# Split-precision K and V projections of the context in the attention stage, with context loads moved one batch earlier

A Trainium2 kernel in raw Bass, reviewed for correctness before it was run.

## The reference

~~~python
import numpy as np
import jax
import jax.numpy as jnp
def _softmax(x, axis=-1):
    return jax.nn.softmax(x, axis=axis)
def _gelu(x):
    return jax.nn.gelu(x, approximate=True)
def _silu(x):
    return jax.nn.silu(x)
def _sigmoid(x):
    return jax.nn.sigmoid(x)
def _layernorm(x, axis=-1, eps=1e-05):
    m = jnp.mean(x, axis=axis, keepdims=True)
    v = jnp.var(x, axis=axis, keepdims=True)
    return (x - m) / jnp.sqrt(v + eps)
def _scatter_add(tgt, idx, src, axis=0):
    return tgt.at[idx].add(src)
def _segment_sum(src, seg, n):
    return jax.ops.segment_sum(src, seg, n)
kernel_name = 'mk_flamingo_gated_d1_seqx_r4_aeed24'
def setup_inputs(seed: int=0):
    np.random.seed(seed)
    _w = jnp.asarray
    def _rec_inputs():
        import jax
        import jax.numpy as jnp
        _rk = jax.random.key(seed)
        x = -0.0002928 + 1 * jax.random.normal(jax.random.fold_in(_rk, 1), (16, 256, 256), jnp.float32)
        _lenS = 256 - jax.random.randint(jax.random.fold_in(_rk, 7), (16,), 0, max(1, 256 // 4) + 1, jnp.int32)
        _lenS2 = 256 - jax.random.randint(jax.random.fold_in(_rk, 8), (16,), 0, max(1, 256 // 4) + 1, jnp.int32)
        _ctx_1024P = jax.random.normal(jax.random.fold_in(_rk, 11), (16, 16, 256), jnp.float32)
        _ctx_1024c = jax.random.dirichlet(jax.random.fold_in(_rk, 511), 0.3 * jnp.ones((16,), jnp.float32), (16, 256))
        _ctx_1024t = jnp.einsum('bsk,bkd->bsd', _ctx_1024c, _ctx_1024P)
        _ctx_1024t = _ctx_1024t * jax.lax.rsqrt(jnp.mean(jnp.square(_ctx_1024t)) + 1e-12) * 0.953939
        ctx_1024 = -1.39393e-06 + 0.999914 * (_ctx_1024t + 0.3 * jax.random.normal(jax.random.fold_in(_rk, 611), (16, 256, 256), jnp.float32))
        _g = jax.random.normal(jax.random.fold_in(_rk, 9001), (2, 1), jnp.float32)
        _g = jnp.sign(_g) * jnp.maximum(jnp.abs(_g), 1.0) + (_g == 0) * 1.0
        g_xattn = _g[0]
        g_ffn = _g[1]
        return (x, ctx_1024, g_xattn, g_ffn)
    x, ctx_1024, g_xattn, g_ffn = _rec_inputs()
    def _L0_xattn_setup():
        import jax, jax.numpy as jnp
        import numpy as np
        D_MODEL = 256
        N_HEADS = 16
        D_K = D_MODEL // N_HEADS
        key = jax.random.key(seed)
        ks = jax.random.split(key, 11)
        B, S = (2, 512)
        scale = 0.02
        inp = {'q': jax.random.normal(ks[0], (B, S, D_MODEL), jnp.float32), 'k': jax.random.normal(ks[1], (B, S, D_MODEL), jnp.float32), 'v': jax.random.normal(ks[2], (B, S, D_MODEL), jnp.float32), 'w_q': jax.random.normal(ks[3], (D_MODEL, D_MODEL), jnp.float32) * scale, 'b_q': jnp.zeros((D_MODEL,), jnp.float32), 'w_k': jax.random.normal(ks[4], (D_MODEL, D_MODEL), jnp.float32) * scale, 'b_k': jnp.zeros((D_MODEL,), jnp.float32), 'w_v': jax.random.normal(ks[5], (D_MODEL, D_MODEL), jnp.float32) * scale, 'b_v': jnp.zeros((D_MODEL,), jnp.float32), 'w_o': jax.random.normal(ks[6], (D_MODEL, D_MODEL), jnp.float32) * scale, 'b_o': jnp.zeros((D_MODEL,), jnp.float32)}
        return inp
    _L0_xattn_all = _L0_xattn_setup()
    _L0_xattn_in = {k: v for k, v in _L0_xattn_all.items() if k in ('w_q', 'b_q', 'w_k', 'b_k', 'w_v', 'b_v', 'w_o', 'b_o')}
    del _L0_xattn_all
    def _L0_ffn_setup():
        import jax, jax.numpy as jnp
        import numpy as np
        E, K = (8, 2)
        key = jax.random.key(seed)
        ks = jax.random.split(key, 5)
        B, S, H, I = (2, 256, 256, 1024)
        scale_h = 1.0 / np.sqrt(H)
        scale_i = 1.0 / np.sqrt(I)
        return {'hidden_states': jax.random.normal(ks[0], (B, S, H), jnp.float32), 'conf_w': jax.random.normal(ks[1], (E, H), jnp.float32) * 0.1 * scale_h, 'conf_b': jnp.zeros((E,), jnp.float32), 'gate_w': jax.random.normal(ks[2], (E, I, H), jnp.float32) * scale_h, 'up_w': jax.random.normal(ks[3], (E, I, H), jnp.float32) * scale_h, 'down_w': jax.random.normal(ks[4], (E, H, I), jnp.float32) * scale_i, 'wealth': jnp.ones((E,), jnp.float32)}
    _L0_ffn_all = _L0_ffn_setup()
    _L0_ffn_in = {k: v for k, v in _L0_ffn_all.items() if k in ('conf_w', 'conf_b', 'gate_w', 'up_w', 'down_w', 'wealth')}
    del _L0_ffn_all
    return {'x': x, 'ctx_1024': ctx_1024, 'g_xattn': g_xattn, 'g_ffn': g_ffn, 'L0_xattn_w_q': _L0_xattn_in['w_q'], 'L0_xattn_b_q': _L0_xattn_in['b_q'], 'L0_xattn_w_k': _L0_xattn_in['w_k'], 'L0_xattn_b_k': _L0_xattn_in['b_k'], 'L0_xattn_w_v': _L0_xattn_in['w_v'], 'L0_xattn_b_v': _L0_xattn_in['b_v'], 'L0_xattn_w_o': _L0_xattn_in['w_o'], 'L0_xattn_b_o': _L0_xattn_in['b_o'], 'L0_ffn_conf_w': _L0_ffn_in['conf_w'], 'L0_ffn_conf_b': _L0_ffn_in['conf_b'], 'L0_ffn_gate_w': _L0_ffn_in['gate_w'], 'L0_ffn_up_w': _L0_ffn_in['up_w'], 'L0_ffn_down_w': _L0_ffn_in['down_w'], 'L0_ffn_wealth': _L0_ffn_in['wealth']}
def reference(x, ctx_1024, g_xattn, g_ffn, L0_xattn_w_q, L0_xattn_b_q, L0_xattn_w_k, L0_xattn_b_k, L0_xattn_w_v, L0_xattn_b_v, L0_xattn_w_o, L0_xattn_b_o, L0_ffn_conf_w, L0_ffn_conf_b, L0_ffn_gate_w, L0_ffn_up_w, L0_ffn_down_w, L0_ffn_wealth):
    import jax
    import jax.numpy as jnp
    def _L0_xattn_ref(q, k, v, w_q, b_q, w_k, b_k, w_v, b_v, w_o, b_o):
        import jax, jax.numpy as jnp
        import numpy as np
        D_MODEL = 256
        N_HEADS = 16
        D_K = D_MODEL // N_HEADS
        B, S, _ = q.shape
        def proj(x, w, b):
            return (x @ w.T + b).reshape(B, S, N_HEADS, D_K).transpose(0, 2, 1, 3)
        qh = proj(q, w_q, b_q)
        kh = proj(k, w_k, b_k)
        vh = proj(v, w_v, b_v)
        scores = jnp.einsum('bhqd,bhkd->bhqk', qh, kh) / jnp.sqrt(jnp.asarray(D_K, jnp.float32))
        attn = jax.nn.softmax(scores, axis=-1)
        out = jnp.einsum('bhqk,bhkd->bhqd', attn, vh)
        out = out.transpose(0, 2, 1, 3).reshape(B, S, D_MODEL)
        return out @ w_o.T + b_o
    def _L0_ffn_ref(hidden_states, conf_w, conf_b, gate_w, up_w, down_w, wealth):
        import jax, jax.numpy as jnp
        import numpy as np
        E, K = (8, 2)
        x = hidden_states
        confidences = jax.nn.sigmoid(jnp.einsum('bsh,eh->bse', x, conf_w) + conf_b)
        bids = confidences * wealth
        top_bids, selected_experts = jax.lax.top_k(bids, K)
        sorted_bids = -jnp.sort(-bids, axis=-1)
        payments = jnp.broadcast_to(sorted_bids[..., K:K + 1], top_bids.shape)
        routing_weights = jax.nn.softmax(top_bids, axis=-1)
        combine = jnp.sum(jax.nn.one_hot(selected_experts, E, dtype=x.dtype) * routing_weights[..., None], axis=2)
        def ffn(gw, uw, dw):
            g = jnp.einsum('bsh,ih->bsi', x, gw)
            u = jnp.einsum('bsh,ih->bsi', x, uw)
            return jnp.einsum('bsi,hi->bsh', jax.nn.silu(g) * u, dw)
        expert_out = jax.vmap(ffn)(gate_w, up_w, down_w)
        output = jnp.einsum('ebsh,bse->bsh', expert_out, combine)
        return output
    x = x + jnp.tanh(g_xattn[0]) * _L0_xattn_ref(_layernorm(x, axis=-1), ctx_1024, ctx_1024, L0_xattn_w_q, L0_xattn_b_q, L0_xattn_w_k, L0_xattn_b_k, L0_xattn_w_v, L0_xattn_b_v, L0_xattn_w_o, L0_xattn_b_o)
    x = x + jnp.tanh(g_ffn[0]) * _L0_ffn_ref(_layernorm(x, axis=-1), L0_ffn_conf_w, L0_ffn_conf_b, L0_ffn_gate_w, L0_ffn_up_w, L0_ffn_down_w, L0_ffn_wealth)
    return x
_drawn_inputs = setup_inputs
def setup_inputs(seed=0):
    import zlib
    import numpy as np
    out = dict(_drawn_inputs(seed))
    spreads = {'L0_xattn_b_q': (0.0, 0.8),
     'L0_xattn_b_k': (0.0, 0.8),
     'L0_xattn_b_v': (0.0, 0.1),
     'L0_xattn_b_o': (0.0, 0.1),
     'L0_ffn_conf_b': (0.0, 0.1),
     'L0_ffn_wealth': (1.0, 0.2)}
    factors = {'L0_xattn_w_q': 7.883, 'L0_xattn_w_k': 8.0}
    for name, (base, spread) in spreads.items():
        noise = np.random.default_rng([zlib.crc32(name.encode()), seed]).standard_normal(out[name].shape)
        drawn = base * np.exp(spread * noise) if base else spread * noise
        out[name] = jnp.asarray(drawn.astype(out[name].dtype))
    for name, factor in factors.items():
        out[name] = (out[name] * factor).astype(out[name].dtype)
    return out
~~~

## The kernel before

This version passed the check below.

Parts that the change does not touch are left out, as marked.

~~~python
import concourse.bass as bass
from concourse import mybir
from contextlib import ExitStack
BATCHES, SEQ, D = 16, 256, 256
HEADS, DK = 16, 16
EXPERTS, INNER = 8, 1024
P = 128
TOKENS = BATCHES * SEQ
HC = D // P
QT = SEQ // P
SLOT = 32
GROUPS = HEADS * SLOT // P
HPG = P // SLOT
STACK = 64
HPP = P // STACK
HPAIRS = HEADS // HPP
SHIFT = 3 * DK
TILE = 256
TT = TILE // P
FIRST = P
REGION = TOKENS + TILE
STAGES = 3
EARLY = 2
KNOWN = 13
ROW = 272
COMB = D
TOKCOL = D + EXPERTS
NFIRST, NCONST = 6, 13
BLOCKS = P // DK // HPP
MISC = 3
IC = INNER // P
PAIRS = IC // 2
WCOLS = 3 * HC * INNER
EPS = 1e-5
FAR = -3.0e38
# ... lines 36 to 38 left out
ALU = mybir.AluOpType
ACT = mybir.ActivationFunctionType
AX = mybir.AxisListType
def build_program(nc, x, ctxT, wq, wk, wv, wo, bq, bk, bv, bo, confT, conf_b, wealth, g_attn, g_ffn,
                  gate_T, up_T, down_T, ident, tri, expert_row, expert_no, token_no, ones_at, pick_rows, pad_rows, out):
    disp = nc.dram_tensor("dispatched", [EXPERTS * REGION, ROW], fp32, kind="Internal").ap()
    with ExitStack() as keep:
        def sb(stack, name, shape, dt=fp32):
            return stack.enter_context(nc.sbuf_tensor(name, shape, dt))
        def sem(name):
            return keep.enter_context(nc.semaphore(name))
# ... lines 50 to 70 left out
        @block.sync
        def _(sp):
            experts[0](sp, *attention[0](sp))
        @block.tensor
# ... lines 75 to 94 left out
def attention_stage(nc, sb_in, sem, load_third, stage, disp, out, x, ctxT, wq, wk, wv, wo,
                    bq, bk, bv, bo, confT, conf_b, wealth, g_attn, g_ffn, ident, tri,
                    expert_row, expert_no, token_no, ones_at, pick_rows, pad_rows, idn, pads, s_padded, counts, tiles):
    with ExitStack() as own:
# ... lines 99 to 103 left out
        wv_s = sb("wv_s", [P, HC, D])
        xn = sb("xn", [P, QT, D])
        xT = sb("xT", [P, HC, SEQ])
        dense = {what: sb(f"{what}_dense", [P, HC, SEQ]) for what in "QK"}
        x_all = sb("x_all", [P, BATCHES, QT, D])
        high = {what: sb(f"{what}_high", [P, HC, SEQ], f32r) for what in "QK"}
        rest = {what: sb(f"{what}_rest", [P, HC, SEQ], f32r) for what in "QK"}
        picks = {what: sb(f"picks_{what}", [P, QT, P], f32r) for what in ("Q high", "Q rest", "K high", "K rest")}
        q = [sb(f"queries{i}", [P, HPAIRS, SEQ], f32r) for i in range(2)]
        k = [sb(f"keys{i}", [P, HPAIRS, SEQ], f32r) for i in range(2)]
        probs = [sb(f"probs{i}", [P, HPG, QT, SEQ]) for i in range(2)]
        wo_s = sb("wo_s", [P, HC, D])
        bq_s = sb("bq_s", [P, HC])
        bk_s = sb("bk_s", [P, HC])
        bv_s = sb("bv_s", [P, D])
        bo_s = sb("bo_s", [P, D])
        conf_s = sb("conf_s", [P, HC, EXPERTS])
        cb_s = sb("cb_s", [P, QT, EXPERTS])
        wealth_s = sb("wealth_s", [P, QT, EXPERTS])
        eoff = sb("eoff", [P, QT, EXPERTS])
        eno = sb("eno", [P, QT, EXPERTS])
        tok = sb("tok", [P, BATCHES * QT], i32)
        tri_s = sb("tri_s", [P, P])
        before = sb("before", [P, P], f32r)
        ones = sb("ones", [P, P], f32r)
# ... lines 129 to 169 left out
        extra = sb("extra", [1, EARLY])
        posf = sb("posf", [P, 2, QT])
        posi = sb("posi", [P, 2, QT], i32)
        scores = own.enter_context(nc.psum_tensor("scores", [P, HPP * QT, SEQ], fp32))
        maxps = own.enter_context(nc.psum_tensor("maxps", [P, 2, QT, SEQ], fp32))
        pv = own.enter_context(nc.psum_tensor("pv", [P, 512], fp32))
        misc = own.enter_context(nc.psum_tensor("misc", [P, MISC, 2, 256], fp32))
        names = """x_loaded x_rest_loaded ctx_loaded consts_loaded pads_loaded pads_stored consts_made constants_ready
            misc_written ln_stats ln_chain ln_scaled ln_done ln2_chain ln2_stats ln2_scaled
            ln2_done bias_added q_split k_split high_chain unit_written unit_read first_loaded picks_loaded picks_ready half_made shifted max_scored max_taken pv_done pv_read
            sums_inverted first_rows_padded extra_known x2_stored sigmoid_half_ready route_chain masks_ready second_ready
            rows_chain rows_ready scattered count_chain counted values_made
            scale_chain scale2_chain""".split()
        s = {n: sem(n) for n in names}
        misc_read = [sem(f"misc_read{n}") for n in range(MISC)]
        AHEAD, NEXT, LATE = ["K", "TX", "Q"], ["V", "MT"], ["RK"]
        BACK = ["TO0", "TO1", "TN", "WO", "TX2", "LG"]
        FULL = ["V", "TO0", "TO1", "K", "TX", "TN", "WO", "RK", "Q", "TX2", "MT", "LG"]
        class Use:
            def __init__(self, order, before, rounds=None):
                self.order, self.before = order, before
                self.phase, self.rounds = (before % MISC, before // MISC) if rounds is None else (0, rounds)
            def place(self, what):
                n = self.phase + self.order.index(what)
                return n % MISC, self.rounds + n // MISC
            def bank(self, what):
                return misc[:, self.place(what)[0]]
            def freed(self, what):
                return misc_read[self.place(what)[0]]
            def free(self, eng, what):
                n, uses = self.place(what)
                if not (isinstance(uses, int) and uses == 0):
                    eng.wait_ge(misc_read[n], uses)
            def written(self, eng, what):
                eng.wait_ge(s["misc_written"], self.before + (self.order.index(what) + 1))
            def read(self, eng, what):
                n, uses = self.place(what)
                eng.wait_ge(misc_read[n], uses + 1)
        UNITS = ["S0", "S1", "S2", "S3", "S4", "K0", "S5", "S6", "S7", "K1", "Q0", "Q1"]
        STACKS = ["K0", "K1", "Q0", "Q1"]
# ... lines 210 to 240 left out
        EPILOGUE = Use(without(AHEAD, NEXT), after_all(ITER15))
# ... lines 242 to 250 left out
        def of_batch(b, t):
            return x_all[:, bass.ds(b, 1), t, :].rearrange("p o d -> p (o d)")
        def is_first(b):
            return isinstance(b, int) and b == 0
        def chain(eng, name, each, b, behind=0, start=0):
# ... lines 256 to 275 left out
        def sync_attention(sp):
            def load_x(b, loaded="x_loaded"):
                sp.dma_start(x_all[:, b], x[b].rearrange("(t p) d -> p t d", p=P)).then_inc(s[loaded], 16)
            def load(of_all, name):
                for to, of in of_all:
                    sp.dma_start(to, of).then_inc(s[name], 16)
            def load_ctx(b, par):
                if not is_first(b):
                    sp.wait_ge(s["ctx_loaded"], b * 16)
                sp.dma_start(cT[par][:], ctxT[bass.ds(b, 1)].rearrange("o (c p) s -> p (o c) s", p=P)).then_inc(s["ctx_loaded"], 16)
            load_x(0)
            first = ((idn[:], ident), (wk_s[:], wk.rearrange("(c p) n -> p c n", p=P)), (bk_s[:], bk),
# ... lines 288 to 293 left out
            load_ctx(1, 1)
            sp.wait_ge(s["x_loaded"], 16)
            load_x(1)
            consts = ((wv_s[:], wv.rearrange("(c p) n -> p c n", p=P)), (bv_s[:], bv),
# ... lines 298 to 305 left out
            def store_shift(b, par, use):
                use.read(sp, "MT")
                for u in range(HPP):
                    row_ = u * STACK + SHIFT
                    sp.dma_start(q[par][row_:row_ + 1].bitcast(fp32), max_rows[u * HPAIRS:(u + 1) * HPAIRS].bitcast(fp32)).then_inc(s["shifted"], 16)
            for b in range(2, BATCHES):
                load_x(b, "x_rest_loaded")
            store_shift(0, 0, PRO1)
            sp.wait_ge(s["pads_loaded"], 16)
            sp.dma_start(out[TOKENS:], pads[:, 0:D]).then_inc(s["pads_stored"], 16)
            for e in range(EARLY):
                sp.dma_start(disp[e * REGION:e * REGION + FIRST], pads[:]).then_inc(s["first_rows_padded"], 16)
            def store_residual(b, use):
                use.read(sp, "WO")
                sp.dma_start(out[bass.ds(b * SEQ, SEQ)].rearrange("(t p) d -> p t d", p=P),
                             x_all[:, bass.ds(b, 1)].rearrange("p o t d -> p (o t) d")).then_inc(s["x2_stored"], 16)
            def body(b, par, use, ahead, nxt, back, late):
                if ahead:
                    sp.wait_ge(s["misc_written"], use.before)
                    load_ctx(b + 2, par)
                if back:
                    store_residual(b - 1, use)
                if nxt:
                    store_shift(b + 1, 1 - par, use)
            over_batches(sp, body)
            sp.wait_ge(s["scattered"], KNOWN * 16 * 2 * QT)
            return (lambda: store_residual(BATCHES - 1, EPILOGUE), lambda: pad_experts(sp, range(EXPERTS // 2)))
        def tensor_attention(pe):
            mm = nc.tensor.matmul
            def turn(source, what, use):
                use.free(pe, what)
                for t in range(QT):
                    for c in range(HC):
                        last = nc.tensor.transpose(use.bank(what)[:, c, t * P:(t + 1) * P], source[:, t, c * P:(c + 1) * P], idn[:])
                last.then_inc(s["misc_written"], 1)
            def turn_x(b, use):
                pe.wait_ge(s["ln_done"], b * QT + QT)
                turn(xn, "TX", use)
            def project(weights, source, what, use):
                use.free(pe, what)
                for o in range(HC):
                    for c in range(HC):
                        last = mm(use.bank(what)[:, o, :], weights[:, c, o * P:(o + 1) * P], source[:, c, :], start=c == 0, stop=c == HC - 1)
                last.then_inc(s["misc_written"], 1)
            def project_q(use):
                use.read(pe, "TX")
                project(wq_s, xT, "Q", use)
            def project_k(b, par, use):
                pe.wait_ge(s["ctx_loaded"], b * 16 + 16)
                project(wk_s, cT[par], "K", use)
            def project_v(par, use):
                use.free(pe, "V")
                for t in range(QT):
                    for c in range(HC):
                        last = mm(use.bank("V")[:, t, :], cT[par][:, c, t * P:(t + 1) * P], wv_s[:, c, :], start=c == 0, stop=c == HC - 1)
                last.then_inc(s["misc_written"], 1)
            def write_unit(n):
                if not (isinstance(n, int) and n == 0):
                    pe.wait_ge(s["unit_read"], n)
            def stack(b, what, c, n):
                if c == 0:
                    pe.wait_ge(s["q_split" if what == "Q" else "k_split"], b + 1)
                write_unit(n)
                for i in range(QT):
                    for part, source in (("high", high), ("rest", rest)):
                        for half in range(HPP):
                            r = slice(half * STACK, (half + 1) * STACK)
                            last = mm(scores[:, half * QT + i, :], picks[f"{what} {part}"][r, i, :], source[what][r, c, :],
# ... lines 374 to 385 left out
            def turn_maxima(b, use):
                pe.wait_ge(s["max_taken"], b * HPAIRS + HPAIRS)
                use.free(pe, "MT")
                for t in range(QT):
                    last = nc.tensor.transpose(use.bank("MT")[0:HEADS, 0, t * P:(t + 1) * P], max_neg[:, t, :], idn[:])
                last.then_inc(s["misc_written"], 1)
            def score(b, par, pair):
                if pair == 0:
# ... lines 394 to 416 left out
            def turn_heads(b, t, use):
# ... lines 418 to 420 left out
                for g in range(GROUPS):
                    last = nc.tensor.transpose(use.bank(f"TO{t}")[:, g // 2, (g % 2) * P:(g % 2 + 1) * P], oS[:, g, t * P:(t + 1) * P], idn[:])
                last.then_inc(s["misc_written"], 1)
            def turn_normed(use):
                use.read(pe, "TO1")
                turn(on, "TN", use)
            def attn_out(use):
                use.read(pe, "TN")
                use.free(pe, "WO")
                for t in range(QT):
                    for c in range(HC):
                        last = mm(use.bank("WO")[:, t, :], oT[:, c, t * P:(t + 1) * P], wo_s[:, c, :], start=c == 0, stop=c == HC - 1)
                last.then_inc(s["misc_written"], 1)
            def turn_x2(b, par, use):
                pe.wait_ge(s["ln2_done"], b * QT + QT)
                turn(row[par], "TX2", use)
            def logits(use):
                use.read(pe, "TX2")
                use.free(pe, "LG")
                for t in range(QT):
                    for c in range(HC):
                        last = mm(use.bank("LG")[:, t, 0:EXPERTS], x2T[:, c, t * P:(t + 1) * P], conf_s[:, c, :], start=c == 0, stop=c == HC - 1)
                last.then_inc(s["misc_written"], 1)
            def ranks(b, use):
                pe.wait_ge(s["masks_ready"], b + 1)
                use.free(pe, "RK")
                for t in range(QT):
# ... lines 448 to 450 left out
                    last = mm(use.bank("RK")[:, t, 0:EXPERTS], ones[:], macc[:], start=False, stop=True)
                last.then_inc(s["misc_written"], 1)
            def known_counts(use):
                pe.wait_ge(s["rows_ready"], KNOWN)
                use.free(pe, "KNOWN")
                mm(use.bank("KNOWN")[:, 0, 0:EXPERTS], ones[:], macc[:], start=True, stop=True).then_inc(s["misc_written"], 1)
            pe.wait_ge(s["first_loaded"], 16 * NFIRST)
            turn_x(0, PRO0)
# ... lines 459 to 473 left out
            for pair in range(2, HPAIRS):
                max_scores(0, 0, pair, len(STACKS))
                if pair < 6:
                    stack_first(1, STACKS[pair - 2])
            turn_maxima(0, PRO1)
            def body(b, par, use, ahead, nxt, back, late):
                def max_of_next(pair):
                    if nxt:
                        max_scores(b + 1, 1 - par, pair, units_before(b))
                def stack_ahead(what):
                    if ahead:
                        stack(b + 2, what[0], int(what[1]), unit(b, what))
                if nxt:
                    project_v(1 - par, use)
                max_of_next(0)
                if is_last(b):
                    known_counts(use)
                if back:
                    turn_heads(b - 1, 0, use)
                score(b, par, 0)
                if back:
                    turn_heads(b - 1, 1, use)
                max_of_next(1)
                if ahead:
                    project_k(b + 2, par, use)
                score(b, par, 1)
                max_of_next(2)
                if ahead:
                    turn_x(b + 2, use)
                if back:
                    turn_normed(use)
                score(b, par, 2)
                weigh(b, par, 0)
                score(b, par, 3)
                max_of_next(3)
                if back:
                    attn_out(use)
                score(b, par, 4)
# ... lines 512 to 536 left out
                stack_ahead("Q1")
            last_batch = BATCHES - 1
            def turn_last_heads():
                turn_heads(last_batch, 0, EPILOGUE)
                turn_heads(last_batch, 1, EPILOGUE)
            def project_last_out():
                attn_out(EPILOGUE)
                ranks(last_batch - 1, EPILOGUE)
            def count_rows():
                pe.wait_ge(s["rows_ready"], BATCHES)
                EPILOGUE2.free(pe, "COUNT")
                mm(EPILOGUE2.bank("COUNT")[:, 0, 0:EXPERTS], ones[:], macc[:], start=True, stop=True).then_inc(s["misc_written"], 1)
            over_batches(pe, body)
            return (turn_last_heads, lambda: turn_normed(EPILOGUE), project_last_out,
                    lambda: turn_x2(last_batch, last_batch % 2, EPILOGUE), lambda: logits(EPILOGUE),
                    lambda: ranks(last_batch, EPILOGUE2), count_rows)
        def scalar_attention(act):
            def exps(b, pair):
                act.wait_ge(s["unit_written"], unit(b, f"S{pair}") + 1)
                g = pair // 2
                if not (is_first(b) and g < 2):
                    act.wait_ge(s["pv_done"], b * GROUPS + (g - 1))
                at = pair % 2 * HPP
                nc.scalar.activation(probs[g % 2][:, at:at + HPP].rearrange("p u t s -> p (u t) s"), home(b, pair),
                                     ACT.Exp).then_inc(s["unit_read"], 1)
# ... lines 562 to 578 left out
            def read_whole(to, what, use):
                use.written(act, what)
                nc.scalar.activation(to, use.bank(what)[:], ACT.Copy).then_inc(use.freed(what), 1)
            def read_dense(b, what, bias, scale, use):
                use.written(act, what)
# ... lines 584 to 592 left out
            def read_pv(b, g):
                act.wait_ge(s["pv_done"], b * GROUPS + (g + 1))
                nc.scalar.activation(oS[:, g, :], pv[:, 0:SEQ], ACT.Copy).then_inc(s["pv_read"], 1)
            def sigmoid(use):
                use.read(act, "LG")
# ... lines 598 to 601 left out
            def high_part(b, what, use):
                use.read(act, what)
                if not is_first(b):
                    act.wait_ge(s["unit_written"], first_stack_unit(b - 1, what + "1") + 1)
                nc.scalar.activation(high[what][:], dense[what][:], ACT.Copy).then_inc(s["high_chain"], 1)
            act.wait_ge(s["first_loaded"], 16 * NFIRST)
            nc.scalar.activation(bqs[:], bq_s[:], ACT.Copy, scale=DK ** -0.5).then_inc(s["consts_made"], 1)
            act.wait_ge(s["consts_made"], 1)
            for b, use in ((0, PRO0), (1, PRO1)):
# ... lines 611 to 618 left out
                if b == 0:
                    act.wait_ge(s["consts_loaded"], 16 * NCONST)
                    nc.scalar.activation(tg[:], gates[:], ACT.Tanh).then_inc(s["consts_made"], 1)
            def body(b, par, use, ahead, nxt, back, late):
                def stack_ahead(what):
                    if ahead:
# ... lines 625 to 664 left out
        def vector_attention(dve):
            V = nc.vector
            alone = Alone(dve, "dve_awaited", (s["x_loaded"], 16))
            both8 = [P, QT, EXPERTS]
            def spread(column):
                return column[:].unsqueeze(2).to_broadcast(both8)
            def stats_x(b):
# ... lines 672 to 675 left out
                if not is_first(b):
                    alone.wait_ge(s["ln_stats"], b)
                link = chain(alone, "ln_chain", QT, b)
                for t in range(QT):
                    link(V.bn_stats(stats[:, t, :], of_batch(b, t)))
                if not is_first(b):
                    alone.wait_ge(s["ln_done"], b * QT)
                for t in range(QT):
                    last = V.bn_aggr(mv[:, t, :], stats[:, t, :])
# ... lines 685 to 695 left out
                if not is_first(b):
                    dve.wait_ge(s["ln2_done"], b * QT)
                xb = x_all[:, bass.ds(b, 1)].rearrange("p o t d -> p (o t d)")
                V.scalar_tensor_tensor(xb, use.bank("WO")[:].rearrange("p t d -> p (t d)"), tg[:, 0:1], xb,
                                       ALU.mult, ALU.add).then_inc(use.freed("WO"), 1)
                use.read(alone, "WO")
                link = chain(alone, "ln2_chain", QT, b)
                for t in range(QT):
                    link(V.bn_stats(stats2[:, t, :], of_batch(b, t)))
                for t in range(QT):
                    last = V.bn_aggr(mv2[:, t, :], stats2[:, t, :])
                last.then_inc(s["ln2_stats"], 1)
            def read_v(par, use):
                use.written(dve, "V")
                for t in range(QT):
                    last = V.tensor_tensor(v[par][:, t, :, 0:DK], use.bank("V")[:, t, :].rearrange("p (h d) -> p h d", d=DK),
                                           bv_s[:].rearrange("p (h d) -> p h d", d=DK), ALU.add)
                last.then_inc(use.freed("V"), 1)
            def maxima(b, pair):
                dve.wait_ge(s["max_scored"], b * HPAIRS + (pair + 1))
                to = max_neg[:].rearrange("p t (u n) -> p u t n", u=HPP)[:, :, :, pair]
                V.tensor_reduce(to, maxps[:], AX.X, ALU.max, negate=True).then_inc(s["max_taken"], 1)
            def read_maxima(b, use):
                use.written(dve, "MT")
                if not is_first(b):
                    dve.wait_ge(s["shifted"], b * (16 * HPP))
                V.tensor_copy(max_rows[:], use.bank("MT")[0:HEADS, 0, :]).then_inc(use.freed("MT"), 1)
            def read_logits(b, use):
                use.written(dve, "LG")
                V.tensor_tensor(z[:], use.bank("LG")[:, :, 0:EXPERTS], cb_s[:], ALU.add).then_inc(use.freed("LG"), 1)
            def first_choice(b):
                dve.wait_ge(s["sigmoid_half_ready"], b + 1)
# ... lines 728 to 746 left out
            def positions(b, par, use):
                use.written(dve, "RK")
                if not is_first(b):
                    dve.wait_ge(s["scattered"], b * (16 * 2 * QT))
                V.tensor_tensor(u8[:], use.bank("RK")[:, :, 0:EXPERTS], eoff[:], ALU.add).then_inc(use.freed("RK"), 1)
                use.read(dve, "RK")
                dve.wait_ge(s["second_ready"], b + 1)
# ... lines 754 to 779 left out
            def rest_part(b, what):
                dve.wait_ge(s["high_chain"], b * 2 + (1 if what == "K" else 2))
                V.tensor_tensor(rest[what][:], dense[what][:], high[what][:].bitcast(fp32),
                                ALU.subtract).then_inc(s["q_split" if what == "Q" else "k_split"], 1)
            stats_x(0)
            dve.wait_ge(s["picks_loaded"], 16)
# ... lines 786 to 797 left out
            V.memset(ones[:].bitcast(fp32), 1.0).then_inc(s["constants_ready"], 1)
            dve.wait_ge(s["constants_ready"], 1)
            dve.wait_ge(s["consts_loaded"], 16 * NCONST)
            dve.wait_ge(s["consts_made"], 2)
            V.tensor_copy(before[:], tri_s[:])
            read_v(0, PRO1)
            for pair in range(HPAIRS):
                maxima(0, pair)
                if pair == 1:
                    rest_part(1, "K")
                if pair == 2:
                    rest_part(1, "Q")
            read_maxima(0, PRO1)
            def body(b, par, use, ahead, nxt, back, late):
                def max_of_next(pair):
                    if nxt:
                        maxima(b + 1, pair)
                if is_last(b):
                    space_early_experts(use)
                if ahead:
                    stats_x(b + 2)
                if nxt:
                    read_v(1 - par, use)
                max_of_next(0)
                if back:
# ... lines 823 to 865 left out
        def gpsimd_attention(pool):
            G = nc.gpsimd
            alone = Alone(pool, "pool_awaited", (s["half_made"], 1))
            def scale_of(b, name, stats_ready, mv_, rstd_, shift_, done):
                alone.wait_ge(s[stats_ready], b + 1)
                link = chain(alone, name, 3, b)
                link(G.tensor_scalar(rstd_[:], mv_[:, :, 1], EPS, None, ALU.add))
                link(G.tensor_tensor(rstd_[:], rstd_[:], minus_half[:], ALU.pow))
                link(G.tensor_tensor(shift_[:], mv_[:, :, 0], rstd_[:], ALU.mult))
                G.tensor_scalar(shift_[:], shift_[:], -1.0, None, ALU.mult).then_inc(s[done], 1)
            def scale_x(b):
                scale_of(b, "scale_chain", "ln_stats", mv, rstd, shift, "ln_scaled")
            def add_bias(b):
                pool.wait_ge(s["ln_done"], b * QT + QT)
                xb = x_all[:, bass.ds(b, 1)].rearrange("p o t d -> p (o t) d")
                G.tensor_tensor(xb, xb, bo_s[:].unsqueeze(1).to_broadcast([P, QT, D]), ALU.add).then_inc(s["bias_added"], 1)
            def split(b, what, use, units):
                use.read(alone, what)
                if not is_first(b):
                    alone.wait_ge(s["unit_written"], units)
                G.tensor_copy(high[what][:], dense[what][:]).then_inc(s["high_chain"], 1)
                alone.wait_ge(s["high_chain"], b * 2 + (1 if what == "K" else 2))
                G.tensor_tensor(rest[what][:], dense[what][:], high[what][:].bitcast(fp32),
                                ALU.subtract).then_inc(s["q_split" if what == "Q" else "k_split"], 1)
            def scatter(b, par):
                alone.wait_ge(s["rows_ready"], b + 1)
                for t in range(QT):
                    for c in range(2):
                        pool.indirect_dma_start(disp, bass.IndirectOffsetOnAxis(posi[:, c, t:t + 1], axis=0),
# ... lines 895 to 899 left out
            pool.wait_ge(s["first_loaded"], 16 * NFIRST)
            pool.wait_ge(s["ctx_loaded"], 32)
            for n in range(3):
                load_third(pool, 0, n, stage[0])
# ... lines 904 to 910 left out
            def body(b, par, use, ahead, nxt, back, late):
                if ahead:
                    scale_x(b + 2)
                    split(b + 2, "K", use, units_before(b) + (UNITS.index("K1") + 1 - len(UNITS)))
                if back:
                    scale_of(b - 1, "scale2_chain", "ln2_stats", mv2, rstd2, shift2, "ln2_scaled")
                if ahead:
                    split(b + 2, "Q", use, units_before(b))
                if late:
                    scatter(b - 2, par)
                if ahead:
                    add_bias(b + 2)
                if isinstance(b, int) and b in (0, 1, BATCHES - 2):
                    load_third(pool, 1, min(b, 2), stage[1])
            def scatter_next_to_last():
                scatter(BATCHES - 2, BATCHES % 2)
            def scatter_last():
                scatter(BATCHES - 1, (BATCHES - 1) % 2)
                pad_experts(pool, range(EXPERTS // 2, EXPERTS))
            over_batches(pool, body)
            scale_of(BATCHES - 1, "scale2_chain", "ln2_stats", mv2, rstd2, shift2, "ln2_scaled")
            return scatter_next_to_last, scatter_last
        handed = dict(over=attention_over, s=s, units=units_before(BATCHES - 1) + sum(n not in STACKS for n in UNITS))
        return sync_attention, tensor_attention, scalar_attention, vector_attention, gpsimd_attention, handed
def expert_stage(nc, sb_in, sem, load_third, disp, out, idn, tiles, stage, s_stage, s_hi, s_split, s_padded,
                 early_weight, early_token, handed):
    with ExitStack() as own:
# ... lines 938 to 959 left out
        gate = [own.enter_context(nc.psum_tensor(f"gate{i}", [P, 2, TILE], fp32)) for i in range(2)]
        up = [own.enter_context(nc.psum_tensor(f"up{i}", [P, 2, TILE], fp32)) for i in range(2)]
        turned = own.enter_context(nc.psum_tensor("turned", [P, HC, TILE], fp32))
        down = [own.enter_context(nc.psum_tensor(f"down{i}", [P, 512], fp32)) for i in range(TT)]
        flip = own.enter_context(nc.psum_tensor("flip", [P, IC // 2, FIRST], fp32))
# ... lines 965 to 986 left out
        HALVES = [(0, 0), (1, 0), (0, 1), (1, 1), (2, 0), (2, 1)]
# ... lines 988 to 994 left out
        ORDER = [*range(EARLY, EXPERTS), *range(EARLY)]
        def splits_before(e):
            return e - EARLY
        def firsts_by(e):
            return e + 1 if e >= EARLY else EXPERTS
        def over_tiles(eng, name, first, rest, before_rest=None):
            r = eng.alloc_register(name)
            eng.reg_mov(r, 0)
# ... lines 1003 to 1014 left out
            return eng.snap(r)
        def over_tiles_hinted(eng, name, first, rest, before_rest):
            r = eng.alloc_register(name)
            has_rest = eng.alloc_register(name + "_has_rest")
# ... lines 1019 to 1036 left out
        def early_bank(of, e, half):
            return of[(e + half) % 2]
        def sync_experts(sp, store_last, pad_low):
            def load_rows(first_row):
                sp.dma_start(xg[:], disp[bass.ds(first_row, TILE)].rearrange("(t p) d -> p t d", p=P)).then_inc(s_rows, 16)
            def first(e, r, n):
                sp.wait_ge(s_noted, n)
                if e == EXPERTS // 2:
                    sp.wait_ge(s_padded[1], 16 * (EXPERTS // 2))
                load_rows(e * REGION)
            def rest(e, j, r, n):
                sp.wait_ge(s_noted, n)
                load_rows(j * TILE + (e * REGION + FIRST))
            for e in range(EARLY):
                sp.dma_start(xg[:, e], disp[e * REGION:e * REGION + FIRST]).then_inc(s_rows, 16)
            store_last()
            pad_low()
            sp.wait_ge(s["pads_stored"], 16)
            attention_over(sp)
            sp.wait_ge(s_padded[0], 16 * (EXPERTS // 2))
            done = over_tiles(sp, "sp_count", first, rest)
            sp.wait_ge(s_noted, done + EXPERTS)
            load_rows(0)
        def tensor_experts(pe, turn_last_heads, turn_last_normed, project_last_out, turn_last_x2, last_logits,
# ... lines 1061 to 1270 left out
        def vector_experts(dve, out_of_last, route_last, count):
            V = nc.vector
# ... lines 1273 to 1303 left out
            def rest_part(e, m, half, done):
                V.tensor_tensor(lo[:, part(m, half)], stages[e % STAGES][:, part(m, half)],
                                hi[:, part(m, half)].bitcast(fp32), ALU.subtract).then_inc(done[m], 1)
            def before_rest(e, r):
                if e < EARLY:
# ... lines 1309 to 1311 left out
            def rest_of_weights(e, *halves):
                for m, half in halves:
                    dve.wait_ge(s_hi, len(HALVES) * splits_before(e) + HALVES.index((m, half)) + 1)
                    rest_part(e, m, half, s_split)
            def first(e, r, n):
# ... lines 1317 to 1357 left out
        def gpsimd_experts(pool, scatter_next_to_last, scatter_last):
            alone = Alone(pool, "pool_awaited2", (s_stage[0][0], 16))
            def wait_added(firsts, r, t=0):
                alone.wait_ge(s_added, r * (16 * TT) + 16 * (t + 1))
                pool.wait_ge(s_first_added, 16 * (firsts - 1))
            def load_weights(e):
# ... lines 1364 to 1382 left out
            def first(e, r, n):
                if e > EARLY:
                    alone.wait_ge(s_down, n)
                    for m in range(3):
                        pool.wait_ge(s_split[m], 2 * splits_before(e))
# ... lines 1388 to 1390 left out
                pool.indirect_dma_start(out, bass.IndirectOffsetOnAxis(token[:, 0:1], axis=0),
                                        y[:, 0, :], None, compute_op=ALU.add).then_inc(s_first_added, 16)
            def rest(e, j, r, n):
                for t in range(TT):
                    pool.wait_ge(s_y, n * TT + (t + 1))
# ... lines 1396 to 1401 left out
def kernel(x, ctx_1024, g_xattn, g_ffn, L0_xattn_w_q, L0_xattn_b_q, L0_xattn_w_k, L0_xattn_b_k,
# ... lines 1403 to 1415 left out
    def on_partitions(row, repeat=1):
        return np.ascontiguousarray(np.broadcast_to(np.tile(row.reshape(-1), repeat), (P, row.size * repeat)))
# ... lines 1418 to 1423 left out
    for n, terms in enumerate((((0, 2), (1,)), ((0, 1), (2,)))):
        for part in range(2):
            for i in range(BLOCKS):
                for u in range(HPP):
                    for term in terms[part]:
                        for dim in range(DK):
                            pick_rows[DK * (HPP * i + u) + dim, n, part, i % QT, STACK * u + DK * term + dim] = 1
    ones_at = np.zeros((P, 1), np.float32)
    ones_at[SHIFT::STACK] = 1
    experts = np.arange(EXPERTS, dtype=np.float32)
    arrays = {
        "x": a(x),
        "ctxT": np.ascontiguousarray(a(ctx_1024).transpose(0, 2, 1)),
        "wq": head_columns(a(L0_xattn_w_q)),
        "wk": head_columns(a(L0_xattn_w_k)),
        "wv": np.ascontiguousarray(a(L0_xattn_w_v).T),
        "wo": np.ascontiguousarray(a(L0_xattn_w_o).T),
        "bq": head_rows(a(L0_xattn_b_q)),
        "bk": head_rows(a(L0_xattn_b_k)),
        "bv": on_partitions(a(L0_xattn_b_v)),
        "bo": on_partitions(a(L0_xattn_b_o)),
        "confT": np.ascontiguousarray(a(L0_ffn_conf_w).T),
        "conf_b": on_partitions(a(L0_ffn_conf_b), QT),
        "wealth": on_partitions(a(L0_ffn_wealth), QT),
        "g_attn": on_partitions(a(g_xattn)),
# ... lines 1449 to 1462 left out
    handles = {name: nc.dram_tensor(name, list(v.shape), mybir.dt.from_np(v.dtype), kind="ExternalInput").ap()
               for name, v in arrays.items()}
    out = nc.dram_tensor("out", [TOKENS + P, D], fp32, kind="ExternalOutput").ap()
# ... lines 1466 to 1469 left out
~~~

## The change

The K and V projections of the batch loop stop using plain fp32 matmuls. The context and the two weight matrices are each split into a float32r high part and a float32r remainder, and every projection becomes three accumulated products: high·high, high·rest and rest·high. The Vector engine splits the weights once in the prologue, and GpSimd splits each context tile one batch before it is needed. To make room for that, the context loads run one batch earlier, and a seventeenth padding context keeps the loop body uniform.

~~~diff
--- before.py
+++ after.py
@@ -112,8 +112,12 @@
         q = [sb(f"queries{i}", [P, HPAIRS, SEQ], f32r) for i in range(2)]
         k = [sb(f"keys{i}", [P, HPAIRS, SEQ], f32r) for i in range(2)]
         probs = [sb(f"probs{i}", [P, HPG, QT, SEQ]) for i in range(2)]
         wo_s = sb("wo_s", [P, HC, D])
+        w_high = {what: sb(f"w{what}_high", [P, HC, D], f32r) for what in "kv"}
+        w_rest = {what: sb(f"w{what}_rest", [P, HC, D], f32r) for what in "kv"}
+        c_high = [sb(f"ctx_high{i}", [P, HC, SEQ], f32r) for i in range(2)]
+        c_rest = [sb(f"ctx_rest{i}", [P, HC, SEQ], f32r) for i in range(2)]
         bq_s = sb("bq_s", [P, HC])
         bk_s = sb("bk_s", [P, HC])
         bv_s = sb("bv_s", [P, D])
         bo_s = sb("bo_s", [P, D])
@@ -178,9 +182,9 @@
             misc_written ln_stats ln_chain ln_scaled ln_done ln2_chain ln2_stats ln2_scaled
             ln2_done bias_added q_split k_split high_chain unit_written unit_read first_loaded picks_loaded picks_ready half_made shifted max_scored max_taken pv_done pv_read
             sums_inverted first_rows_padded extra_known x2_stored sigmoid_half_ready route_chain masks_ready second_ready
             rows_chain rows_ready scattered count_chain counted values_made
-            scale_chain scale2_chain""".split()
+            scale_chain scale2_chain ctx_high_made ctx_split w_high_made w_split""".split()
         s = {n: sem(n) for n in names}
         misc_read = [sem(f"misc_read{n}") for n in range(MISC)]
         AHEAD, NEXT, LATE = ["K", "TX", "Q"], ["V", "MT"], ["RK"]
         BACK = ["TO0", "TO1", "TN", "WO", "TX2", "LG"]
@@ -319,11 +323,17 @@
                 use.read(sp, "WO")
                 sp.dma_start(out[bass.ds(b * SEQ, SEQ)].rearrange("(t p) d -> p t d", p=P),
                              x_all[:, bass.ds(b, 1)].rearrange("p o t d -> p (o t) d")).then_inc(s["x2_stored"], 16)
             def body(b, par, use, ahead, nxt, back, late):
-                if ahead:
+                if isinstance(b, int) and ahead:
                     sp.wait_ge(s["misc_written"], use.before)
                     load_ctx(b + 2, par)
+                    if b == 1:
+                        use.written(sp, "V")
+                        load_ctx(b + 3, 1 - par)
+                elif ahead:
+                    sp.wait_ge(s["ctx_split"], b - 1)
+                    load_ctx(b + 3, 1 - par)
                 if back:
                     store_residual(b - 1, use)
                 if nxt:
                     store_shift(b + 1, 1 - par, use)
@@ -357,8 +367,25 @@
                 use.free(pe, "V")
                 for t in range(QT):
                     for c in range(HC):
                         last = mm(use.bank("V")[:, t, :], cT[par][:, c, t * P:(t + 1) * P], wv_s[:, c, :], start=c == 0, stop=c == HC - 1)
+                last.then_inc(s["misc_written"], 1)
+            def three_terms(high, rest, high2, rest2):
+                return [(l, r, c) for l, r in ((high, high2), (high, rest2), (rest, high2)) for c in range(HC)]
+            def project_k_in_parts(b, par, use):
+                pe.wait_ge(s["ctx_split"], b - 2)
+                use.free(pe, "K")
+                terms = three_terms(w_high["k"], w_rest["k"], c_high[par], c_rest[par])
+                for o in range(HC):
+                    for n, (l, r, c) in enumerate(terms):
+                        last = mm(use.bank("K")[:, o, :], l[:, c, o * P:(o + 1) * P], r[:, c, :], start=n == 0, stop=n == len(terms) - 1)
+                last.then_inc(s["misc_written"], 1)
+            def project_v_in_parts(par, use):
+                use.free(pe, "V")
+                terms = three_terms(c_high[par], c_rest[par], w_high["v"], w_rest["v"])
+                for t in range(QT):
+                    for n, (l, r, c) in enumerate(terms):
+                        last = mm(use.bank("V")[:, t, :], l[:, c, t * P:(t + 1) * P], r[:, c, :], start=n == 0, stop=n == len(terms) - 1)
                 last.then_inc(s["misc_written"], 1)
             def write_unit(n):
                 if not (isinstance(n, int) and n == 0):
                     pe.wait_ge(s["unit_read"], n)
@@ -482,10 +509,12 @@
                         max_scores(b + 1, 1 - par, pair, units_before(b))
                 def stack_ahead(what):
                     if ahead:
                         stack(b + 2, what[0], int(what[1]), unit(b, what))
-                if nxt:
+                if isinstance(b, int) and b < 2:
                     project_v(1 - par, use)
+                elif nxt:
+                    project_v_in_parts(1 - par, use)
                 max_of_next(0)
                 if is_last(b):
                     known_counts(use)
                 if back:
@@ -493,10 +522,12 @@
                 score(b, par, 0)
                 if back:
                     turn_heads(b - 1, 1, use)
                 max_of_next(1)
-                if ahead:
+                if isinstance(b, int) and ahead:
                     project_k(b + 2, par, use)
+                elif ahead:
+                    project_k_in_parts(b + 2, par, use)
                 score(b, par, 1)
                 max_of_next(2)
                 if ahead:
                     turn_x(b + 2, use)
@@ -545,8 +576,9 @@
             def count_rows():
                 pe.wait_ge(s["rows_ready"], BATCHES)
                 EPILOGUE2.free(pe, "COUNT")
                 mm(EPILOGUE2.bank("COUNT")[:, 0, 0:EXPERTS], ones[:], macc[:], start=True, stop=True).then_inc(s["misc_written"], 1)
+            pe.wait_ge(s["w_split"], 2)
             over_batches(pe, body)
             return (turn_last_heads, lambda: turn_normed(EPILOGUE), project_last_out,
                     lambda: turn_x2(last_batch, last_batch % 2, EPILOGUE), lambda: logits(EPILOGUE),
                     lambda: ranks(last_batch, EPILOGUE2), count_rows)
@@ -704,8 +736,12 @@
                     link(V.bn_stats(stats2[:, t, :], of_batch(b, t)))
                 for t in range(QT):
                     last = V.bn_aggr(mv2[:, t, :], stats2[:, t, :])
                 last.then_inc(s["ln2_stats"], 1)
+            def split_weights(n, what, raw):
+                V.tensor_copy(w_high[what][:], raw[:]).then_inc(s["w_high_made"], 1)
+                dve.wait_ge(s["w_high_made"], n + 1)
+                V.tensor_tensor(w_rest[what][:], raw[:], w_high[what][:].bitcast(fp32), ALU.subtract).then_inc(s["w_split"], 1)
             def read_v(par, use):
                 use.written(dve, "V")
                 for t in range(QT):
                     last = V.tensor_tensor(v[par][:, t, :, 0:DK], use.bank("V")[:, t, :].rearrange("p (h d) -> p h d", d=DK),
@@ -806,8 +842,10 @@
                 if pair == 1:
                     rest_part(1, "K")
                 if pair == 2:
                     rest_part(1, "Q")
+                if pair >= 6:
+                    split_weights(pair - 6, "kv"[pair - 6], (wk_s, wv_s)[pair - 6])
             read_maxima(0, PRO1)
             def body(b, par, use, ahead, nxt, back, late):
                 def max_of_next(pair):
                     if nxt:
@@ -878,8 +916,14 @@
             def add_bias(b):
                 pool.wait_ge(s["ln_done"], b * QT + QT)
                 xb = x_all[:, bass.ds(b, 1)].rearrange("p o t d -> p (o t) d")
                 G.tensor_tensor(xb, xb, bo_s[:].unsqueeze(1).to_broadcast([P, QT, D]), ALU.add).then_inc(s["bias_added"], 1)
+            def split_ctx(c, par, use):
+                alone.wait_ge(s["ctx_loaded"], c * 16 + 16)
+                use.written(alone, "V")
+                G.tensor_copy(c_high[par][:], cT[par][:]).then_inc(s["ctx_high_made"], 1)
+                alone.wait_ge(s["ctx_high_made"], c - 2)
+                G.tensor_tensor(c_rest[par][:], cT[par][:], c_high[par][:].bitcast(fp32), ALU.subtract).then_inc(s["ctx_split"], 1)
             def split(b, what, use, units):
                 use.read(alone, what)
                 if not is_first(b):
                     alone.wait_ge(s["unit_written"], units)
@@ -919,8 +963,12 @@
                 if late:
                     scatter(b - 2, par)
                 if ahead:
                     add_bias(b + 2)
+                if isinstance(b, int) and b == 1:
+                    split_ctx(3, 1, use)
+                if ahead and not is_first(b):
+                    split_ctx(b + 3, 1 - par, use)
                 if isinstance(b, int) and b in (0, 1, BATCHES - 2):
                     load_third(pool, 1, min(b, 2), stage[1])
             def scatter_next_to_last():
                 scatter(BATCHES - 2, BATCHES % 2)
@@ -1432,9 +1480,9 @@
     ones_at[SHIFT::STACK] = 1
     experts = np.arange(EXPERTS, dtype=np.float32)
     arrays = {
         "x": a(x),
-        "ctxT": np.ascontiguousarray(a(ctx_1024).transpose(0, 2, 1)),
+        "ctxT": np.ascontiguousarray(a(ctx_1024)[[*range(BATCHES), BATCHES - 1]].transpose(0, 2, 1)),
         "wq": head_columns(a(L0_xattn_w_q)),
         "wk": head_columns(a(L0_xattn_w_k)),
         "wv": np.ascontiguousarray(a(L0_xattn_w_v).T),
         "wo": np.ascontiguousarray(a(L0_xattn_w_o).T),
~~~

## The check

The check is the build for the chip, then a run in the instruction-level simulator with its race detector on. The run must end, and the outputs must be finite and agree with the reference within bounds. The ways it can end:

A. it passes
B. a data race: two accesses to the same memory (SBUF, PSUM or DRAM) that nothing orders, a PSUM bank conflict among them
C. a semaphore race: a wait that different increments can meet, or an increment or clear that is not ordered with a wait and can change what the wait sees
D. deadlock or hang: instructions wait on each other for ever, whether the build finds the cycle, the simulator stops, or the run times out
E. NaN or inf turns up in an output or on the way
F. wrong values: finite, but they differ from the reference by more than the check allows
G. a read of memory that was never written or still holds another tile's data, or an access out of bounds
H. the build refuses the kernel: no space, an operand or instruction that the hardware rules do not allow, or a check of the builder such as low-precision accumulation
I. the chip stops the program with an error

## The review, before the run

Batches 0, 1, 14 and 15 are peeled (integer `b`), and 2 to 13 run in the loop. Trips 0 and 1 keep the raw `project_k` and `project_v`. The part-wise versions start at trip 2.

**Split context, GpSimd to TensorE (least trusted).**
- `split_ctx(c)` raises `ctx_split` to c-2, so context 3 gives 1 and context 4 gives 2.
- `project_k_in_parts(b + 2)` waits for `ctx_split` >= b, which covers its context.
- `project_v_in_parts(1 - par, use)` has no wait on `ctx_split`, only `use.free(pe, "V")`.
- From trip 3 on this is covered. V of batch b+1 follows K of the same batch, and that K waited in trip b-1.
- At trip 2, V is for batch 3 and reads `c_high[1]` and `c_rest[1]`. K of batch 3 ran in trip 1 as the raw `project_k`, which waits for `ctx_loaded` and a free bank, not for `ctx_split`. TensorE's first `ctx_split` wait is the K of trip 2, after this V.

An indirect order was looked for:
- In trip 1 GpSimd runs `scale_x(3)`, split K, `scale_of(0)`, split Q, `add_bias(3)`, then `split_ctx(3, 1, use)`.
- The last GpSimd result that the visible TensorE waits reach is `q_split` >= 4, for the Q stack. That comes before `add_bias` and `split_ctx`.
- The bank counts are 3 + 5 + 5 + 11 = 24 uses before trip 2, taking the prologue as 3 and 5. So V takes bank 0 and waits for the trip-1 TX2 read, which depends on `scale_of(0)`, also earlier.
- MT and LG lead back to Vector and ScalarE work that needs nothing later from GpSimd.
- `pe.wait_ge(s["w_split"], 2)` concerns weights only.

Nothing visible orders the first write of `c_high[1]` and `c_rest[1]` before their first read. The timing is close too: three GpSimd operations of 512 elements per partition run against two stack units on TensorE. An early read would also meet unwritten bytes.

**Raw context `cT`.**
- Context 4 goes into `cT[0]` after `use.written(sp, "V")`, that is after V of batch 2. This is safe.
- In the loop, `sp.wait_ge(s["ctx_split"], b - 1)` is exactly the split of context b+1, the one being replaced.
- At b=2, raw K of batch 3 also read `cT[1]`. GpSimd's `use.read(alone, "K")` precedes `split_ctx(3)`, so that read is ordered.

**Reuse of the split buffers.** `split_ctx(b + 3, 1 - par, use)` waits for V of trip b, the last reader of the old context. K of that context came earlier on TensorE. Safe.

**Weights.** `split_weights` runs at pairs 6 and 7 with waits of 1 and 2. `w_split` reaches 2, and TensorE waits for 2. The load of `wk_s` is ordered through `max_scored`. Safe.

**Hang.** Trip b's K needs the end of GpSimd's trip b-1, which needs the load issued in sync's trip b-1. The prologue wait on `w_split` follows `turn_maxima`, and Vector does not need TensorE's loop to reach it. No cycle found.

**End of loop.** Context 16 exists: `[[*range(BATCHES), BATCHES - 1]]`. Its split is never consumed, and no visible wait asks for `ctx_split` 14. Whether the expert stage reuses that memory, and what would then order it, rests on hidden code. This is a smaller doubt.

**PSUM.** The six-matmul groups run one after another within a bank. Under the PSUM page of the Trainium skill, a new start clears the bank's written bits but not its data, so the finished half survives.

**Space.** The eight new tensors take 2 KiB each, 16 KiB per partition. A rough estimate of the rest is about 190 KiB with two 24 KiB weight stages. The SBUF page of the Trainium skill gives about 208 KiB usable, so the fit is tight and hidden allocations decide it.

**Numerics.** Only rest·rest is dropped. The dtypes follow the existing `high`/`rest` pattern.

Chances: A 11%, B 72%, C 2%, D 2%, E 2%, F 1%, G 3%, H 6%, I 1%.
Forecast: B.

## The result

The version failed with a data race.

~~~text
RaceCondition: Single-core race (core 0)
READ(ctx_high1) without proper synchronization with prior op WRITE(ctx_high1) which is Pool instruction #44, but this READ is only synchronized with Pool instructions through #42.
Prior Instruction I-7882 :  PL TensorCopy wait:S[misc_written]>=14 out=[dt.float32r@ctx_high1_set:[[512, 128], [1, 512]]] in=[dt.float32@ctxT1_set:[[512, 128], [1, 512]]]  update:S[ctx_high_made]++1
Current Instruction I-1186 :  PE Matmult wait:S[misc_read0]>=R[PE_tmp_1183] out=[dt.float32@misc_set:[[1536, 128], [1, 256]]] in=[dt.float32r@wv_high_set:[[512, 128], [1, 256]], dt.float32r@ctx_high1_set:[[512, 128], [1, 128]]] start_tensor_calc=True stop_tensor_calc=False tile_size=(128, 128) tile_position=(0, 0) 
~~~

## The repair

A later version passed the same check. Against the failing version:

~~~diff
--- before.py
+++ after.py
@@ -373,19 +373,20 @@
                 return [(l, r, c) for l, r in ((high, high2), (high, rest2), (rest, high2)) for c in range(HC)]
             def project_k_in_parts(b, par, use):
                 pe.wait_ge(s["ctx_split"], b - 2)
                 use.free(pe, "K")
                 terms = three_terms(w_high["k"], w_rest["k"], c_high[par], c_rest[par])
                 for o in range(HC):
                     for n, (l, r, c) in enumerate(terms):
                         last = mm(use.bank("K")[:, o, :], l[:, c, o * P:(o + 1) * P], r[:, c, :], start=n == 0, stop=n == len(terms) - 1)
                 last.then_inc(s["misc_written"], 1)
-            def project_v_in_parts(par, use):
+            def project_v_in_parts(b, par, use):
+                pe.wait_ge(s["ctx_split"], b - 2)
                 use.free(pe, "V")
                 terms = three_terms(c_high[par], c_rest[par], w_high["v"], w_rest["v"])
                 for t in range(QT):
                     for n, (l, r, c) in enumerate(terms):
                         last = mm(use.bank("V")[:, t, :], l[:, c, t * P:(t + 1) * P], r[:, c, :], start=n == 0, stop=n == len(terms) - 1)
                 last.then_inc(s["misc_written"], 1)
             def write_unit(n):
                 if not (isinstance(n, int) and n == 0):
                     pe.wait_ge(s["unit_read"], n)
@@ -507,19 +508,19 @@
                 def max_of_next(pair):
                     if nxt:
                         max_scores(b + 1, 1 - par, pair, units_before(b))
                 def stack_ahead(what):
                     if ahead:
                         stack(b + 2, what[0], int(what[1]), unit(b, what))
                 if isinstance(b, int) and b < 2:
                     project_v(1 - par, use)
                 elif nxt:
-                    project_v_in_parts(1 - par, use)
+                    project_v_in_parts(b + 1, 1 - par, use)
                 max_of_next(0)
                 if is_last(b):
                     known_counts(use)
                 if back:
                     turn_heads(b - 1, 0, use)
                 score(b, par, 0)
                 if back:
                     turn_heads(b - 1, 1, use)
                 max_of_next(1)
~~~

## Why

**The fault.** `project_v_in_parts(par, use)` reads `c_high[par]` and `c_rest[par]`, which GpSimd writes in `split_ctx`. Its only wait is `use.free(pe, "V")`, which waits for a PSUM bank to be read and says nothing about the context split. `project_k_in_parts` does wait on `ctx_split`. V is covered only when a part-wise K of the same context came earlier on TensorE.

That is missing once, at the change from raw to part-wise projections:

- In trips 0 and 1 (integer `b`), TensorE takes `project_k(b + 2, par, use)`. K of context 3 is therefore issued in trip 1 as the raw version, which waits for `ctx_loaded` and a free bank, not for `ctx_split`.
- In trip 1, GpSimd runs `split_ctx(3, 1, use)` near the end of its body, after `split(b + 2, "Q", ...)` and `add_bias(b + 2)`.
- Trip 2 begins on TensorE with `project_v_in_parts(1 - par, use)`. With `par` 0 it reads `c_high[1]` and `c_rest[1]`, the split of context 3.
- TensorE's first wait on `ctx_split` is in the K of trip 2, which follows that V in code order.

**How the message arises.** The write waits on `misc_written` >= 14. Taking the two prologue sets as 3 and 5 bank uses and trip 0 as 5, trip 1 starts at 13. Its V is the 14th, which is the `use.written(alone, "V")` of `split_ctx(3, 1, use)`. The output `ctx_high1` fits.

Trip 1 makes 11 more bank uses, so trip 2 starts at 24, and V falls on bank 0. The read indeed waits on `misc_read0`, with a register value, as in a loop trip. It has `start_tensor_calc=True`, a `wv_high` operand and a 128-column slice of `ctx_high1`, so, with the bank wait on it, it is the first V matmul.

That bank wait follows the ScalarE or Vector read of trip 1's TX2. It leads back to nothing on GpSimd as late as the split. The message says the read is ordered only through Pool #42, while the write is #44. If each GpSimd operation counts as one, #42 is the subtraction for Q, which raises `q_split`, and #43 is `add_bias`. That mapping is an inference, because the prologue and the numbering are not fully visible.

**The repair.** The working line is `pe.wait_ge(s["ctx_split"], b - 2)` at the head of `project_v_in_parts`. The new `b` parameter and the call with `b + 1` only supply its number.

In trip 2 the value is 3 - 2 = 1. Only GpSimd raises `ctx_split`, and `split_ctx(c)` brings it to c - 2, so context 3 makes it 1. The increment sits on the subtraction into `c_rest`, which starts only after the wait on `ctx_high_made`. One wait therefore covers both buffers.

This is a cure: it creates the missing producer-to-consumer order and does not hide an access. From trip 3 on it adds no new order, since K of the same context has already waited for the same value one trip earlier. No line of the repair is unrelated. The repaired version passed the same check, so the wait closes no cycle.

**What stays open.** The race stopped the failing run at `c_high[1]`. The read of `c_rest[1]` lacked the same order by the code, but no message shows it. How often TensorE would really have arrived first is not shown.

## On a chip

Yes, it could do harm: the overview page of the Trainium skill says the engines run in parallel and synchronise only through semaphores, so TensorE could read `ctx_high1` or `ctx_rest1` before or while GpSimd fills it and give batch 3 a wrong V. Whether it happens depends on timing, and no chip run is shown.

## The review in hindsight

The review was right, in both letter and place. The deciding step was to pair each reader of the split buffers with its own wait and then test the one trip where the earlier K was still the raw version: "TensorE's first `ctx_split` wait is the K of trip 2, after this V." It then looked for an indirect order, and its count of 24 bank uses put V on bank 0, which the message's `misc_read0` bears out. Its claim that visible waits reach GpSimd only up to the Q split, before `add_bias` and `split_ctx`, fits the gap between #42 and #44.

Its smaller doubts, SBUF space and the reuse of the buffers after the loop, were not borne out: the failing version reached the simulator, and the repaired version passed with the same buffers. No real flaw shows in the reasoning on the fault.

## What to carry to other kernels

When a loop switches from one form of a step to another after its first trips, check every reader of the new buffers on the first trip that uses them. A reader that relies on an earlier instruction's wait loses it where that earlier instruction was still the old form. A wait for a free PSUM bank is there for the output and need not order the operands. Give each consumer its own wait on the producer's semaphore: in this repair it adds no new order in later trips and was needed in the first.
